# Slot rotation of the gated product in the SwiGLU chunks: PSUM and SBUF placement, and the Vector engine's wait for a free slot

A Trainium2 kernel in raw Bass, reviewed for correctness before it was run.

## The reference

~~~python
import numpy as np
import jax
import jax.numpy as jnp
def _softmax(x, axis=-1):
    return jax.nn.softmax(x, axis=axis)
def _gelu(x):
    return jax.nn.gelu(x, approximate=True)
def _silu(x):
    return jax.nn.silu(x)
def _sigmoid(x):
    return jax.nn.sigmoid(x)
def _layernorm(x, axis=-1, eps=1e-05):
    m = jnp.mean(x, axis=axis, keepdims=True)
    v = jnp.var(x, axis=axis, keepdims=True)
    return (x - m) / jnp.sqrt(v + eps)
def _scatter_add(tgt, idx, src, axis=0):
    return tgt.at[idx].add(src)
def _segment_sum(src, seg, n):
    return jax.ops.segment_sum(src, seg, n)
kernel_name = 'mk_seq_postln_d1_jaxref_r4_0c1eed'
def setup_inputs(seed: int=0):
    np.random.seed(seed)
    _w = jnp.asarray
    def _L0_attn_setup():
        import jax, jax.numpy as jnp
        import numpy as np
        B, T, D = (8, 1024, 256)
        LN_EPS = 1e-05
        def _diagonal_ssm_layer(x, Wd, bd, Wi, bi, gamma, beta):
            decays = jax.nn.sigmoid(jnp.einsum('btd,de->bte', x, Wd) + bd)
            inj = jnp.einsum('btd,de->bte', x, Wi) + bi
            def step(h, di):
                d, i = di
                h = d * h + i
                return (h, h)
            h0 = jnp.zeros((x.shape[0], x.shape[2]), dtype=x.dtype)
            _, states = jax.lax.scan(step, h0, (decays.transpose(1, 0, 2), inj.transpose(1, 0, 2)))
            states = states.transpose(1, 0, 2)
            mean = jnp.mean(states, axis=-1, keepdims=True)
            var = jnp.var(states, axis=-1, keepdims=True)
            normed = (states - mean) * jax.lax.rsqrt(var + LN_EPS) * gamma + beta
            return normed + x
        key = jax.random.key(seed)
        k0, k1, k2 = jax.random.split(key, 3)
        scale = 0.02
        x = jax.random.normal(k0, (B, T, D), dtype=jnp.float32)
        Wd = jax.random.normal(k1, (D, D), dtype=jnp.float32) * scale
        bd = jnp.full((D,), 1.4, dtype=jnp.float32)
        Wi = jax.random.normal(k2, (D, D), dtype=jnp.float32) * scale
        bi = jnp.zeros((D,), dtype=jnp.float32)
        gamma = jnp.ones((D,), dtype=jnp.float32)
        beta = jnp.zeros((D,), dtype=jnp.float32)
        return {'x': x, 'Wd': Wd, 'bd': bd, 'Wi': Wi, 'bi': bi, 'gamma': gamma, 'beta': beta}
    _L0_attn_in = _L0_attn_setup()
    def _L0_ffn_setup():
        import jax, jax.numpy as jnp
        import numpy as np
        E, K = (8, 4)
        B, S, D = (4, 256, 256)
        H = D * 2 * 4 // 3
        def _swiglu(u, w1, w2, w3):
            h = jnp.einsum('...d,hd->...h', u, w1)
            v = jnp.einsum('...d,hd->...h', u, w2)
            return jnp.einsum('...h,dh->...d', jax.nn.sigmoid(h) * h * v, w3)
        key = jax.random.key(seed)
        ks = jax.random.split(key, 9)
        std = 0.02
        return {'x': jax.random.normal(ks[0], (B, S, D), jnp.float32), 'Wg': jax.random.normal(ks[1], (E, D), jnp.float32) * std, 'routing_bias': jnp.zeros((E,), jnp.float32), 'W1': jax.random.normal(ks[2], (E, H, D), jnp.float32) * std, 'W2': jax.random.normal(ks[3], (E, H, D), jnp.float32) * std, 'W3': jax.random.normal(ks[4], (E, D, H), jnp.float32) * std, 'Ws1': jax.random.normal(ks[5], (H, D), jnp.float32) * std, 'Ws2': jax.random.normal(ks[6], (H, D), jnp.float32) * std, 'Ws3': jax.random.normal(ks[7], (D, H), jnp.float32) * std}
    _L0_ffn_in = _L0_ffn_setup()
    _d = {'L0_attn_x': _L0_attn_in['x'], 'L0_attn_Wd': _L0_attn_in['Wd'], 'L0_attn_bd': _L0_attn_in['bd'], 'L0_attn_Wi': _L0_attn_in['Wi'], 'L0_attn_bi': _L0_attn_in['bi'], 'L0_attn_gamma': _L0_attn_in['gamma'], 'L0_attn_beta': _L0_attn_in['beta'], 'L0_ffn_Wg': _L0_ffn_in['Wg'], 'L0_ffn_routing_bias': _L0_ffn_in['routing_bias'], 'L0_ffn_W1': _L0_ffn_in['W1'], 'L0_ffn_W2': _L0_ffn_in['W2'], 'L0_ffn_W3': _L0_ffn_in['W3'], 'L0_ffn_Ws1': _L0_ffn_in['Ws1'], 'L0_ffn_Ws2': _L0_ffn_in['Ws2'], 'L0_ffn_Ws3': _L0_ffn_in['Ws3']}
    _x0 = _d['L0_attn_x']
    _d['L0_attn_x'] = jax.random.normal(jax.random.fold_in(jax.random.key(seed), 1), (2, 2048, 256), dtype=_x0.dtype)
    del _x0
    return _d
def reference(L0_attn_x, L0_attn_Wd, L0_attn_bd, L0_attn_Wi, L0_attn_bi, L0_attn_gamma, L0_attn_beta, L0_ffn_Wg, L0_ffn_routing_bias, L0_ffn_W1, L0_ffn_W2, L0_ffn_W3, L0_ffn_Ws1, L0_ffn_Ws2, L0_ffn_Ws3):
    def _L0_attn_ref(x, Wd, bd, Wi, bi, gamma, beta):
        import jax, jax.numpy as jnp
        import numpy as np
        B, T, D = (8, 1024, 256)
        LN_EPS = 1e-05
        def _diagonal_ssm_layer(x, Wd, bd, Wi, bi, gamma, beta):
            decays = jax.nn.sigmoid(jnp.einsum('btd,de->bte', x, Wd) + bd)
            inj = jnp.einsum('btd,de->bte', x, Wi) + bi
            def step(h, di):
                d, i = di
                h = d * h + i
                return (h, h)
            h0 = jnp.zeros((x.shape[0], x.shape[2]), dtype=x.dtype)
            _, states = jax.lax.scan(step, h0, (decays.transpose(1, 0, 2), inj.transpose(1, 0, 2)))
            states = states.transpose(1, 0, 2)
            mean = jnp.mean(states, axis=-1, keepdims=True)
            var = jnp.var(states, axis=-1, keepdims=True)
            normed = (states - mean) * jax.lax.rsqrt(var + LN_EPS) * gamma + beta
            return normed + x
        return _diagonal_ssm_layer(x, Wd, bd, Wi, bi, gamma, beta)
    def _L0_ffn_ref(x, Wg, routing_bias, W1, W2, W3, Ws1, Ws2, Ws3):
        import jax, jax.numpy as jnp
        import numpy as np
        E, K = (8, 4)
        B, S, D = (4, 256, 256)
        H = D * 2 * 4 // 3
        def _swiglu(u, w1, w2, w3):
            h = jnp.einsum('...d,hd->...h', u, w1)
            v = jnp.einsum('...d,hd->...h', u, w2)
            return jnp.einsum('...h,dh->...d', jax.nn.sigmoid(h) * h * v, w3)
        gate = jnp.einsum('bsd,ed->bse', x, Wg) + routing_bias
        _, top_idx = jax.lax.top_k(gate, K)
        mask = jax.nn.one_hot(top_idx, E, dtype=gate.dtype).sum(-2)
        masked_gate = jnp.where(mask > 0, gate, -jnp.inf)
        probs = jax.nn.softmax(masked_gate, axis=-1)
        weights = probs * mask
        out = _swiglu(x, Ws1, Ws2, Ws3)
        h1 = jnp.einsum('bsd,ehd->ebsh', x, W1)
        h2 = jnp.einsum('bsd,ehd->ebsh', x, W2)
        eo = jnp.einsum('ebsh,edh->ebsd', jax.nn.sigmoid(h1) * h1 * h2, W3)
        out = out + jnp.einsum('ebsd,bse->bsd', eo, weights)
        return out
    x = L0_attn_x
    x = _layernorm(x + _L0_attn_ref(x, L0_attn_Wd, L0_attn_bd, L0_attn_Wi, L0_attn_bi, L0_attn_gamma, L0_attn_beta), axis=-1)
    x = _layernorm(x + _L0_ffn_ref(x, L0_ffn_Wg, L0_ffn_routing_bias, L0_ffn_W1, L0_ffn_W2, L0_ffn_W3, L0_ffn_Ws1, L0_ffn_Ws2, L0_ffn_Ws3), axis=-1)
    return x
_drawn_inputs = setup_inputs
def setup_inputs(seed=0):
    import zlib
    import numpy as np
    out = dict(_drawn_inputs(seed))
    spreads = {'L0_attn_bd': (1.399999976158142, 0.2),
     'L0_attn_bi': (0.0, 0.1),
     'L0_attn_gamma': (1.0, 0.2),
     'L0_attn_beta': (0.0, 0.1),
     'L0_ffn_routing_bias': (0.0, 0.8)}
    factors = {'L0_ffn_Wg': 5.618,
     'L0_ffn_W1': 4.065,
     'L0_ffn_W2': 3.999,
     'L0_ffn_W3': 4.004,
     'L0_ffn_Ws1': 3.615,
     'L0_ffn_Ws2': 3.563,
     'L0_ffn_Ws3': 3.561}
    for name, (base, spread) in spreads.items():
        noise = np.random.default_rng([zlib.crc32(name.encode()), seed]).standard_normal(out[name].shape)
        drawn = base * np.exp(spread * noise) if base else spread * noise
        out[name] = jnp.asarray(drawn.astype(out[name].dtype))
    for name, factor in factors.items():
        out[name] = (out[name] * factor).astype(out[name].dtype)
    return out
~~~

## The kernel before

This version passed the check below.

Parts that the change does not touch are left out, as marked.

~~~python
from contextlib import ExitStack
import numpy as np
import concourse.bass as bass
from concourse import mybir
P = 128
ALU = mybir.AluOpType
ACT = mybir.ActivationFunctionType
F32 = mybir.dt.float32
F16 = mybir.dt.float16
U32 = mybir.dt.uint32
AX_X = mybir.AxisListType.X
I32 = mybir.dt.int32
LN_EPS = 1e-5
TT = 512
JT = TT // P
TB = 256
JB = TB // P
TL = 384
JL = TL // P
XS = 16.0
WS = 64.0
def dims(H, D):
# ... lines 23 to 33 left out
def build(nc, xT, x_tok, small, wpack, out):
    E1 = wpack.shape[0]
    E = E1 - 1
    K = 4
    N, D = x_tok.shape
    B = 2
    H = 682
    FC, REM, KD = dims(H, D)
    NC = FC + 1
    NT = N // P
    NSTEP = N // TT
    AHEAD = 2
    EARLY = NSTEP - AHEAD
    NS = N // TB
    S1 = 9
    SA = S1 * JB // JL
    assert SA * JL == S1 * JB
    S2 = NS - S1
    NR = (K * N // P + 2 * E) // JB
    MW = KD * (2 * FC + 1) * P
    DW = NC * D
    HVS = 4
    SLOTS = 3
    GS = 3
    FLIGHT = 3
    FIELD_BITS = 7
    FIELD = 1 << FIELD_BITS
    R2 = 64
    Q = 32
    QV = REM - Q
    MIXED = [(0, Q + 2 * QV), (R2, R2 + Q)]
    BIG = 32768.0
    GW = E + K
    CHOSEN = 3.0e38
    PAST = -3.0e38
    EARLY_TILES = NT - JT
    EARLY_CHOSEN = 12
    MID_CHOSEN = 24
    OG, OB, OR, OC, OGW = 0, D, 2 * D, 2 * D + E, 2 * D + E + 4
    OGC = OGW + KD * E
    OW = OGC + 2 * KD
    SM = OW + 2 * KD * D
    NG = K * N // P + 2 * E
    LOADS = 16 * JL
    TAIL_BANK = 3
    assert small.shape[1] == SM and KD == 2 and B == 2 and JB == 2 and NG * P < BIG
    assert HVS == 4 and NC == 6
    assert NT < FIELD and NR < FIELD and (NG + 1) * FIELD ** 2 < 1 << 24
    OWN = [[], [0, 1], [2], [3], [4], [5], [6]]
    EXTRA = [0, 2, 2, 3, 2, 0, 0]
    assert OWN[-1]
    assert len(EXTRA) == S2 and sum(EXTRA) == S1 and sorted(sum(OWN, [])) == list(range(S2))
    RW = D + E
    xs = nc.dram_tensor("rows_by_place", [NG * P, RW], F32, kind="Internal").ap()
    xs_values = xs[:, 0:D].bitcast(F16)
    ctx = ExitStack()
    with ctx:
        def sb(name, shape, dt):
            return ctx.enter_context(nc.sbuf_tensor(name, shape, dt))
        def sem(name):
            return ctx.enter_context(nc.semaphore(name))
# ... lines 95 to 112 left out
        XT = B + 1
        xt = [*xt, kt(12)]
        SETW = (MW + DW) // (KD * TT) + 1
# ... lines 116 to 161 left out
        SH = 2
        xb = ([sb(f"xb{n}", [P, 2 * KD, TB], F16) for n in range(2)]
              + [sb(f"xb_odd{n}", [P, 2 * KD, TB], F16) for n in range(2)]
              + [sb(f"xb_tail{n}", [P, 2 * KD, TL], F16) for n in range(2)])
        sil = sb("sil", [P, SLOTS, TL], F32)
        g32 = sb("g32", [P, SLOTS, TL], F32)
        g_hi = sb("g_hi", [P, NC, TL], F16)
        g_lo = sb("g_lo", [P, FC, TL], F16)
        eb = sb("eb", [P, JL, D], F32)
# ... lines 171 to 179 left out
        psA = ctx.enter_context(nc.psum_tensor("psA", [P, 4, 512], F32))
        psB = ctx.enter_context(nc.psum_tensor("psB", [P, 2, 512], F32))
        psC = ctx.enter_context(nc.psum_tensor("psC", [P, 2, 512], F32))
        small_loaded = sem("small_loaded")
        first_half_loaded = sem("first_half_loaded")
        wdi_loaded = [sem(f"wdi_loaded{m}") for m in range(KD)]
        sigmoid_loaded = sem("sigmoid_loaded")
        passed = sem("passed")
        xT_loaded = [sem(f"xT_loaded{b}") for b in range(B + 1)]
        x_loaded = [sem(f"x_loaded{b}") for b in range(B)]
        first_x_loaded = [sem(f"first_x_loaded{b}") for b in range(B)]
        weights_loaded = sem("weights_loaded")
        bases_written = sem("bases_written")
        consts_ready = sem("consts_ready")
        pool_steps = sem("pool_steps")
        convert_steps = sem("convert_steps")
        products_ready = sem("products_ready")
        products_read = sem("products_read")
        table_loaded = sem("table_loaded")
        dve_steps = sem("dve_steps")
        u_filled = [sem(f"u_filled{b}") for b in range(B)]
        residual_ready = sem("residual_ready")
        half_beta_ready = sem("half_beta_ready")
        shared_high_ready = sem("shared_high_ready")
        shared_low_ready = sem("shared_low_ready")
        states_ready = sem("states_ready")
        states_turned = sem("states_turned")
        states_read = sem("states_read")
        moments1_ready = sem("moments1_ready")
        moments2_ready = sem("moments2_ready")
        rstd1_ready = sem("rstd1_ready")
        rstd2_ready = sem("rstd2_ready")
        first_normed = sem("first_normed")
        y_ready = sem("y_ready")
        y_high_ready = sem("y_high_ready")
        y_low_ready = sem("y_low_ready")
        sums_ready = sem("sums_ready")
        centring_steps = sem("centring_steps")
        turned_weights_ready = sem("turned_weights_ready")
        beta_summed = sem("beta_summed")
        beta_part_ready = sem("beta_part_ready")
        parts_summed = sem("parts_summed")
        parts_copied = sem("parts_copied")
        parts_turned = sem("parts_turned")
        parts_ready = sem("parts_ready")
        gate_steps = sem("gate_steps")
        logits_ready = sem("logits_ready")
        shifted_ready = sem("shifted_ready")
        exps_ready = sem("exps_ready")
        early_steps = sem("early_steps")
        route_steps = sem("route_steps")
        mask_ready = sem("mask_ready")
        ranks_ready = sem("ranks_ready")
        blocks_ready = sem("blocks_ready")
        places_ready = sem("places_ready")
        pad_places_ready = sem("pad_places_ready")
        payload_ready = sem("payload_ready")
        scattered = [[sem(f"scattered{k}_{i}") for i in range(FLIGHT if k == 0 else 2)] for k in range(K)]
        pads_written = [sem(f"pads_written{e}") for e in range(E)]
        weight_set_ready = sem("weight_set_ready")
        first_high_ready = sem("first_high_ready")
        first_low_ready = sem("first_low_ready")
        rows_marked = sem("rows_marked")
        sets_free = sem("sets_free")
        xb_loaded = sem("xb_loaded")
        row_weights_loaded = sem("row_weights_loaded")
        spare_filled = sem("spare_filled")
        up_ready = sem("up_ready")
        silu_ready = sem("silu_ready")
        gated_ready = sem("gated_ready")
        gated_high_ready = sem("gated_high_ready")
        high_doubled = sem("high_doubled")
        gated_low_ready = sem("gated_low_ready")
        down_ready = sem("down_ready")
        down_read = sem("down_read")
        rows_stored = sem("rows_stored")
        rows_gathered = [sem(f"rows_gathered{q}") for q in range(GS)]
        lot_ready = sem("lot_ready")
        norm_steps = sem("norm_steps")
        groups_normed = sem("groups_normed")
        last_normed = sem("last_normed")
        pool_moments_ready = sem("pool_moments_ready")
        pool_lot_steps = sem("pool_lot_steps")
        pool_lot_ready = sem("pool_lot_ready")
        out_stored = sem("out_stored")
        def two_groups(rows):
            return rows.rearrange("p j d -> p d j")
        def pair_stats(stats, q):
            return stats[:, JB * q:JB * (q + 1), :].rearrange("p j c -> p (j c)")
        def chunk_bank(c, T):
            return c % HVS if T <= TB else 2 * (c % 2)
        def second_product(c, T):
            bank = chunk_bank(c, T)
            return psA[:, bank, TB:TB + T] if T <= TB else psA[:, bank + 1, 0:T]
        def down_sum(j):
            return psB[:, j, 0:D] if j < JB else psA[:, TAIL_BANK, 0:D]
        def gated_rows(g, c, r, end, T):
            if isinstance(g, int) and g < 2 or c % SLOTS == 0:
                return g32[r:end, c % SLOTS, 0:T]
            return psC[r:end, c % SLOTS - 1, 0:T]
        block = ctx.enter_context(nc.Block())
        gamma = sm[:, OG:OG + D]
        beta = sm[:, OB:OB + D]
        rb = sm[:, OR:OR + E]
        bd = sm[:, OC:OC + 2]
        bi = sm[:, OC + 2:OC + 4]
        wg = sm[:, OGW:OGW + KD * E]
        gamma_cols = sm[:, OGC:OGC + KD]
        beta_cols = sm[:, OGC + KD:OGC + 2 * KD]
        HALF = 2 * KD * P
        wdi = sm[:, OW:SM].rearrange("p (m w k e) -> p m w k e", m=KD, w=2, k=KD)
        NCONST = 15
        WARM = 10
        steps = range(NSTEP)
        MP = MW // 4
        pieces = [(a * MP, MP) for a in range(4)] + [(MW, DW // 2), (MW + DW // 2, DW // 2)]
        UP_PIECES = 4
        def parts_of(w, a, m):
            return [(wa[w][:, i, a:a + m] if a < MW else w3[w][:, i, a - MW:a - MW + m]) for i in range(2)]
        def whole(a, m):
            return m if a + m < MW + DW else m - D
        LOW_ORDER = [*range(0, NSTEP, B), *range(1, NSTEP, B)]
        def low_rank(s):
            return LOW_ORDER.index(s) + 1
        def step_of(n):
            return B * (n % (NT // B) // JT) + n // (NT // B)
        def tok(s):
            return (s % B) * (N // B) + s // B * TT
        def counted(eng, sem_, value):
            eng.wait_ge(sem_, value)
            eng.sem_inc(passed, 1)
        def one_row(ap, t):
            return ap[:, bass.ds(t, 1), :].rearrange("p a d -> p (a d)")
        def one(ap, t):
            return ap[:, bass.ds(t, 1), :].rearrange("p a d -> p (a d)")
        moves_rows = (nc.sync, nc.scalar)
        def expert_row(eng, e):
            word = eng.value_load(blocks[0:1, bass.ds(e, 1)], min_val=1, max_val=(NG + 1) * FIELD ** 2 - 1)
            groups = eng.snap(word & (FIELD - 1), min_val=1, max_val=NT)
            first = eng.snap((word >> FIELD_BITS) & (FIELD - 1), min_val=0, max_val=NR)
            group = eng.snap(word >> (2 * FIELD_BITS), min_val=0, max_val=NG) if eng in moves_rows else None
            return eng.snap(groups >> 1), eng.snap(groups & 1), first, group
        def pair_rows(eng, p):
            if eng in moves_rows:
                return [expert_row(eng, 2 * p + w) for w in range(2)]
            word = eng.value_load(pairs[0:1, bass.ds(p, 1)], min_val=1, max_val=(NT + 1) * FIELD ** 2 - 1)
            first = eng.snap(word & (FIELD - 1), min_val=0, max_val=NR)
            n = [eng.snap((word >> FIELD_BITS) & (FIELD - 1), min_val=1, max_val=NT),
                 eng.snap(word >> (2 * FIELD_BITS), min_val=1, max_val=NT)]
            return [(eng.snap(n[0] >> 1), eng.snap(n[0] & 1), first, None),
                    (eng.snap(n[1] >> 1), eng.snap(n[1] & 1), eng.snap(first + ((n[0] + 1) >> 1)), None)]
        def early_slot(i):
            return 4 + (SA - i) % 2
        def late_slot(i):
            return (i - S1) % 2
        def expert_blocks(eng, w, row, run):
            full, odd, first, group = row
            turns = eng.snap((full + 1) >> 1)
            def rows_from(n):
                return None if group is None else group + JB * n
            with eng.If(full > 0):
                with eng.Fori(0, turns) as i:
                    run(TB, first + 2 * i, rows_from(2 * i), 2 * w)
                    left = eng.snap(full - 2 * i)
                    with eng.If(left > 1):
                        run(TB, first + (2 * i + 1), rows_from(2 * i + 1), 2 * w + 1)
            with eng.If(odd > 0):
                run(TL, eng.snap(first + full), None if group is None else eng.snap(group + JB * full), 4 + w)
        def blocks_until(eng, e):
            full, odd, first, _ = expert_row(eng, e)
            return eng.snap(eng.snap(first + full) + odd)
        FINISH = [[S1 + q for q in OWN[i]] + list(range(sum(EXTRA[:i]), sum(EXTRA[:i + 1]))) for i in range(S2)]
        LOTS = [i for i in range(S2) if FINISH[i]]
        POOL_LOT = len(LOTS) - 2
        ORDER = []
        for i in range(S2):
            ORDER += [q for q in dict.fromkeys([S1 + i] + FINISH[i]) if q not in ORDER]
        assert sorted(ORDER) == list(range(NS))
        def experts(eng, run, first=None):
            with eng.Fori(0, E // 2) as p:
                pair = pair_rows(eng, p)
                for w in range(2):
                    if first:
                        first(2 * p + w)
                    expert_blocks(eng, w, pair[w], lambda T, b, group, slot: run(w, T, b, group, slot))
        @block.sync
        def _(sp):
            def load_wdi(m):
                first = OW + m * HALF if m else OC
                sp.dma_start(sm[:, first:OW + (m + 1) * HALF], small[:, first:OW + (m + 1) * HALF])\
                    .then_inc(wdi_loaded[m], 16)
            load_wdi(0)
            spare = K * N
            def fill_spare():
                sp.wait_ge(consts_ready, NCONST)
                sp.dma_start(xs[spare:NG * P, :].rearrange("(n p) d -> p n d", p=P),
                             zeros[:, :].unsqueeze(1).to_broadcast([P, NG - spare // P, RW])).then_inc(spare_filled, 16)
            def room_for(b):
                if not isinstance(b, int):
                    counted(sp, xb_loaded, LOADS * b)
                    counted(sp, up_ready, NC * (b - 1))
                    return
                if b > 0:
                    sp.wait_ge(xb_loaded, LOADS * b)
                if b > 1:
                    sp.wait_ge(up_ready, NC * (b - 1))
            def load_shared(b, n, J, slot):
                room_for(b)
# ... lines 388 to 428 left out
            def load_rows(T, b, group, slot):
                room_for(SA + b)
                J = T // P
# ... lines 432 to 453 left out
        def _(pool):
# ... lines 455 to 477 left out
            pool.sem_inc(gated_ready, HVS)
            pool.sem_inc(gated_low_ready, SLOTS)
            pool.sem_inc(rows_stored, 16)
            pool.sem_inc(row_weights_loaded, 16)
# ... lines 482 to 694 left out
        def _(act):
# ... lines 696 to 721 left out
            def copy_sums(s):
                act.wait_ge(parts_summed, s + 1)
                if s:
                    act.wait_ge(parts_turned, s)
                act.activation(part_rows[:, :], psC[:, 0, P * (s % B):P * (s % B + 1)], ACT.Identity,
                               bias=beta_part[:, 0:1]).then_inc(parts_copied, 1)
            def copy_parts(s):
# ... lines 729 to 731 left out
                act.activation(parts[:, s % B, :, :],
                               psC[:, 1, P * (s % B):P * (s % B + 1)]
                               .rearrange("p (t q) -> p t q", q=Q)[:, :, 0:2 * E], ACT.Copy).then_inc(parts_ready, 1)
            def shared_high(i):
# ... lines 736 to 740 left out
            def chunk_steps(g, T):
                def silu(c):
                    act.wait_ge(up_ready, NC * g + c + 1)
                    act.wait_ge(gated_ready, NC * g + c + 1 - SLOTS + HVS)
                    n = P if c < FC else R2
                    r0 = 0 if c < FC else R2
                    act.activation(sil[r0:r0 + n, c % SLOTS, 0:T], psA[0:n, chunk_bank(c, T), 0:T], ACT.Silu,
                                   scale=1.0 / (XS * WS)).then_inc(silu_ready, 1)
                def high(c):
                    act.wait_ge(gated_ready, NC * g + c + 1 + HVS)
                    n = P if c < FC else R2
                    act.activation(g_hi[0:n, c, 0:T], gated_rows(g, c, 0, n, T), ACT.Copy).then_inc(gated_high_ready, 1)
                    if c == FC:
                        act.wait_ge(gated_high_ready, NC * g + c + 1)
                        act.activation(g_hi[R2 + Q:P, c, 0:T], g_hi[0:Q, c, 0:T], ACT.Copy).then_inc(high_doubled, 1)
                return silu, high
# ... lines 757 to 759 left out
            act.wait_ge(beta_summed, 1)
            act.activation(beta_part[:, 0:1], psC[:, 1, 3 * P:3 * P + 1], ACT.Copy).then_inc(beta_part_ready, 1)
            act.wait_ge(beta_part_ready, 1)
            copy_sums(0)
# ... lines 764 to 789 left out
            def ffn_block(g, T=TB, beside=None):
                silu, high = chunk_steps(g, T)
                silu(0)
                for c in range(1, NC):
                    if beside:
                        beside(c - 1)
                    silu(c)
                    high(c - 1)
                high(NC - 1)
            def expert_rows(e, T, b, group, slot):
                ffn_block(b + SA, T)
# ... lines 801 to 803 left out
                J = T // P
# ... lines 805 to 841 left out
            BESIDE = 3
# ... lines 843 to 879 left out
        def _(pe):
# ... lines 881 to 918 left out
            def weight_sums(n):
                if n:
                    pe.wait_ge(centring_steps, KD + 1)
                for k in range(KD):
                    rhs = centred[:, k * E:(k + 1) * E] if n else wg[:, k * E:(k + 1) * E]
                    last = pe.matmul(psC[:, 1, 2 * P + n * E:2 * P + (n + 1) * E], ones32[:, :], rhs,
                                     start=(k == 0), stop=(k == KD - 1))
                last.then_inc(sums_ready, 1)
            def beta_sum():
                pe.wait_ge(turned_weights_ready, 1)
                for k in range(KD):
                    for j in range(JT):
                        last = pe.matmul(psC[Q * j:Q * (j + 1), 1, 3 * P:3 * P + 1], turned_weights[:, 0, k, :],
                                         half_beta_cols[:, k:k + 1], start=(k == 0), stop=(k == KD - 1))
                last.then_inc(beta_summed, 1)
            def gate_sums(s):
# ... lines 935 to 937 left out
                for n, src in enumerate((xt[s % XT], st[b])):
                    for k in range(KD):
                        for j in range(JT):
                            last = pe.matmul(psC[Q * j:Q * (j + 1), 0, P * b:P * (b + 1)],
                                             turned_weights[:, n, k, :], src[:, k, j * P:(j + 1) * P],
                                             start=(n == 0 and k == 0), stop=(n == 1 and k == KD - 1))
                last.then_inc(parts_summed, 1)
            def turn_parts(s):
                pe.wait_ge(parts_copied, s + 1)
                if s >= B:
                    pe.wait_ge(parts_ready, s - B + 1)
                pe.transpose(psC[:, 1, P * (s % B):P * (s % B + 1)], part_rows[:, :], ident[:, :])\
                    .then_inc(parts_turned, 1)
            def ranks():
                pe.wait_ge(mask_ready, 1)
                m = mask_h[:, :, :].rearrange("p t e -> p (t e)")
                pe.matmul(psC[:, 1, 0:NT * E], tri[:, :], m, start=True, stop=True)
                pe.matmul(psC[:, 1, NT * E:2 * NT * E], ones[:, :], m, start=True, stop=True).then_inc(ranks_ready, 1)
            def up(w, g, chunks, T=TB, slot=0, beside=None):
                W = wa[w][:, :, :].rearrange("p s (k c n) -> p s k c n", k=KD, n=P)
# ... lines 958 to 964 left out
                for c in chunks:
                    if T <= TB:
                        before = c - 4 if c >= 4 else (c + 4 if c + 4 < NC else c) - NC
                    else:
                        before = c - 2 if c >= 2 else (-1 if c == 0 else TAIL_BANK - NC)
                    pe.wait_ge(gated_ready, NC * g + before + 1 + HVS)
                    if c == (TAIL_BANK if T <= TB else TAIL_BANK // 2):
                        pe.wait_ge(down_read, g + 1)
# ... lines 973 to 978 left out
            def down(w, g, T=TB):
                W3 = w3[w][:, :, :].rearrange("p s (c d) -> p s c d", d=D)
                for c in range(NC):
                    pe.wait_ge(gated_low_ready, NC * g + c + 1 + SLOTS)
                    if c == FC:
                        pe.wait_ge(high_doubled, g + 1)
# ... lines 985 to 993 left out
            def ffn_block(w, g, T=TB, slot=0, between=None, beside=None):
                up(w, g, range(NC), T, slot, beside)
                if between:
                    between()
# ... lines 998 to 1045 left out
            for _ in range(WARM - 1):
                pe.matmul(psC[:, 0, :], ones[:, :], zeros[:, 0:D].bitcast(F16), start=True, stop=True)
            pe.wait_ge(consts_ready, 3)
            pe.wait_ge(wdi_loaded[0], 16)
# ... lines 1050 to 1080 left out
            def read_sizes(c):
# ... lines 1082 to 1087 left out
                if c > 0:
                    read_first(pair_words[0], c - 1)
            assert E // 2 <= NC
            for g in range(2, SA):
                ffn_block(SH, g, TL, early_slot(g), beside=read_sizes if g == SA - 1 else None)
# ... lines 1093 to 1106 left out
        def _(dve):
# ... lines 1108 to 1175 left out
            def shared_low(i):
# ... lines 1177 to 1182 left out
                if full < m:
                    dve.wait_ge(shared_low_ready, i + 1)
                    for r, end in MIXED:
                        dve.tensor_copy(lo[r:end, full:m], hi[r:end, full:m]).then_inc(shared_low_ready, 1)
            def centre_first():
                dve.wait_ge(sums_ready, 1)
                for k in range(KD):
                    c.add(dve.scalar_tensor_tensor(turned_weights[:, 0, k, 0:E], psC[:, 1, 2 * P:2 * P + E], -1.0 / D,
                                                   wg[:, k * E:(k + 1) * E], ALU.mult, ALU.add))
                c.wait()
# ... lines 1193 to 1196 left out
            def centre_second():
# ... lines 1198 to 1200 left out
                for k in range(KD):
                    ins = dve.scalar_tensor_tensor(turned_weights[:, 1, k, E:2 * E], psC[:, 1, 2 * P + E:2 * P + 2 * E],
                                                   -1.0 / D, centred[:, k * E:(k + 1) * E], ALU.mult, ALU.add)
                ins.then_inc(turned_weights_ready, 1)
# ... lines 1205 to 1235 left out
                t.add(dve.reduce_sum(es[:, :], ex[:, :, :], axis=AX_X))
                t.wait()
                t.add(dve.reciprocal(es[:, :], es[:, :]))
                t.wait()
                dve.scalar_tensor_tensor(y_weights, ex[:, :, :], 1.0 / WS,
                                         es[:, :].unsqueeze(2).to_broadcast([P, NT, E]), ALU.mult, ALU.mult)\
                    .then_inc(payload_ready, 1)
            def count():
                dve.wait_ge(mask_ready, 1)
                dve.wait_ge(ranks_ready, 1)
                t.add(dve.tensor_copy(tot[:, :, :], psC[:, 1, NT * E:2 * NT * E].rearrange("p (t e) -> p e t", e=E)))
                t.wait()
                t.add(dve.tensor_tensor_scan(inc[:, :, :].rearrange(flat), seg[:, :, :].rearrange(flat),
                                             tot[:, :, :].rearrange(flat), 0.0, ALU.mult, ALU.add))
                t.wait()
                t.add(dve.tensor_scalar(cnt_i[:, 0, :], inc[:, :, NT - 1], 1.0, P - 1.0, ALU.mult, ALU.add))
                t.wait()
                t.add(dve.tensor_single_scalar(cnt_i[:, 1, :], cnt_i[:, 0, :], P.bit_length() - 1,
                                               ALU.logical_shift_right))
                t.wait()
                t.add(dve.tensor_scalar(ngroup, cnt_i[:, 1, :], float(JB), None, ALU.max))
                t.wait()
                t.add(dve.tensor_tensor_scan(upto, one8[:, :], ngroup, 0.0, ALU.mult, ALU.add))
                t.wait()
                t.add(dve.tensor_tensor(start, upto, ngroup, ALU.subtract))
                t.add(dve.tensor_tensor(inc[:, :, :], tot[:, :, :], inc[:, :, :], ALU.subtract))
                t.wait()
            def block_counts():
                t.add(dve.tensor_copy(cnt_i[:, 2, :], ngroup))
                t.wait()
                t.add(dve.tensor_single_scalar(cnt_i[:, 1, :], cnt_i[:, 2, :], 1, ALU.logical_shift_right))
                t.wait()
                t.add(dve.tensor_copy(nblock, cnt_i[:, 1, :]))
                t.wait()
                t.add(dve.scalar_tensor_tensor(turns, nblock, 2.0 * JB, ngroup, ALU.mult, ALU.subtract))
                t.add(dve.tensor_tensor_scan(b_upto, one8[:, :], nblock, 0.0, ALU.mult, ALU.add))
                t.wait()
                t.add(dve.tensor_tensor(b_upto, b_upto, nblock, ALU.subtract))
            def block_words():
                t.wait()
                both = turns.rearrange("p (q w) -> p q w", w=2)
                t.add(dve.scalar_tensor_tensor(pair_n[:, :], both[:, :, 1], float(FIELD), both[:, :, 0],
                                               ALU.mult, ALU.add))
                t.add(dve.scalar_tensor_tensor(nblock, start, float(FIELD), b_upto, ALU.mult, ALU.add))
                t.wait()
                t.add(dve.scalar_tensor_tensor(pairs[:, :], pair_n[:, :], float(FIELD),
                                               b_upto.rearrange("p (q w) -> p q w", w=2)[:, :, 0],
                                               ALU.mult, ALU.add))
                t.wait()
                dve.scalar_tensor_tensor(blocks[:, :], nblock, float(FIELD), turns, ALU.mult, ALU.add)\
                    .then_inc(blocks_ready, 1)
            def place_keys():
                t.add(dve.scalar_tensor_tensor(inc[:, :, :], start.unsqueeze(2).to_broadcast([P, E, NT]), -float(P),
                                               inc[:, :, :], ALU.mult, ALU.add))
                t.wait()
                t.add(dve.tensor_tensor(key[:, :, :], inc[:, :, :].rearrange("p e t -> p t e"),
                                        psC[:, 1, 0:NT * E].rearrange("p (t e) -> p t e", e=E), ALU.subtract))
                t.wait()
                t.add(dve.scalar_tensor_tensor(key[:, :, :], key[:, :, :], BIG, mask_h[:, :, :], ALU.add, ALU.mult))
                t.wait()
            def largest_keys(lo, hi):
                for n in range(lo, hi):
                    ins = dve.max(top[:, n, :], key[:, n, :])
                t.add(ins)
            def places():
                t.wait()
                dve.tensor_scalar(place[:, :, :], top[:, :, 0:K].rearrange("p t k -> p k t"), -1.0, BIG,
                                  ALU.mult, ALU.add).then_inc(places_ready, 1)
            def pads():
                t.add(dve.scalar_tensor_tensor(tail, start, float(P), cnt_i[:, 0, :], ALU.mult, ALU.add))
                t.add(dve.tensor_scalar(limit, upto, float(P), None, ALU.mult))
                t.wait()
                t.add(dve.scalar_tensor_tensor(pad[:, :, :], tail.unsqueeze(2).to_broadcast([P, E, JB]), 1.0 - P,
                                               iota_r[:, :].unsqueeze(1).to_broadcast([P, E, JB]), ALU.add, ALU.add))
                t.wait()
                t.add(dve.tensor_tensor(past_limit[:, :, :], pad[:, :, :],
                                        limit.unsqueeze(2).to_broadcast([P, E, JB]), ALU.is_ge))
                t.wait()
                dve.scalar_tensor_tensor(pad_at[:, :, :], past_limit[:, :, :], BIG, pad[:, :, :], ALU.mult, ALU.add)\
                    .then_inc(pad_places_ready, 1)
            def first_low(i):
                a, m = pieces[i]
                hi, lo = parts_of(0, a, m)
                dve.wait_ge(first_high_ready, i + 1)
                if i == 0:
                    dve.wait_ge(sets_free, 1)
                full = whole(a, m)
                dve.scalar_tensor_tensor(lo, stage[:, a:a + m], WS, hi, ALU.mult, ALU.subtract)\
                    .then_inc(first_low_ready, 1)
                if full < m:
                    dve.wait_ge(first_low_ready, i + 1)
                    for r, end in MIXED:
                        dve.tensor_copy(lo[r:end, full:m], hi[r:end, full:m]).then_inc(first_low_ready, 1)
            def chunk_steps(g, T):
                def gated(c):
                    dve.wait_ge(gated_low_ready, NC * g + c + 1)
                    dve.wait_ge(silu_ready, NC * g + c + 1)
                    r0, n = (0, P) if c < FC else (R2, R2)
                    src = second_product(c, T) if c < FC else psA[R2:P, chunk_bank(c, T), 0:T]
                    dve.scalar_tensor_tensor(gated_rows(g, c, 0, n, T), src, 1.0 / (XS * WS),
                                             sil[r0:r0 + n, c % SLOTS, 0:T], ALU.mult, ALU.mult).then_inc(gated_ready, 1)
                def low(c):
                    dve.wait_ge(gated_high_ready, NC * g + c + 1)
                    if c < FC:
                        rows = [(g_lo[:, c, 0:T], 0, P)]
                    else:
                        rows = [(g_hi[R2:R2 + Q, c, 0:T], 0, Q), (g_hi[Q:REM, c, 0:T], Q, REM)]
                    for dst, r, end in rows:
                        last = dve.tensor_tensor(dst, gated_rows(g, c, r, end, T), g_hi[r:end, c, 0:T], ALU.subtract)
                    last.then_inc(gated_low_ready, 1)
                return gated, low
            def ffn_block(g, T=TB, beside=None):
                gated, low = chunk_steps(g, T)
                for c in range(NC):
                    gated(c)
                    if beside:
                        beside(c)
                    if c:
                        low(c - 1)
                low(NC - 1)
                if beside:
                    beside(NC)
            gated_first, low_first = chunk_steps(0, TL)
            def add_shared(g, tiles):
                dve.wait_ge(down_ready, g + 1)
                for j, n in enumerate(tiles):
                    ins = dve.scalar_tensor_tensor(one(y, n), down_sum(j), 1.0 / WS, one(y, n), ALU.mult, ALU.add)
                ins.then_inc(down_read, 1)
            t = Tally(dve, dve_steps)
            dve.wait_ge(wdi_loaded[0], 16)
            centre_first()
            centre_second()
            dve.wait_ge(consts_ready, NCONST)
            for s, m in ((0, 0), (0, 1), (1, 0)):
                scan(s, m)
            dve.wait_ge(small_loaded, 16)
            for s in steps:
                first_norm(s)
                if s - 1 in (0, 2):
                    low_rows(s - 1)
                if s + 2 < NSTEP:
                    scan(s + 2, 0)
                if 1 <= s <= len(pieces):
                    shared_low(s - 1)
                if s == EARLY:
                    gated_first(0)
                    gated_first(1)
            early = Tally(dve, early_steps)
            late = Tally(dve, route_steps)
            t = early
            def routed_beside(g):
                def step(c):
                    if g == 1 and c == 0:
                        largest_late()
                        choose(EARLY_CHOSEN, MID_CHOSEN)
                    elif g == 1 and c == 1:
                        choose(MID_CHOSEN, NT)
                        mark_chosen()
                    elif g == 1 and c in (2, 3):
                        low_half(4, c - 2)
                        if c == 3:
                            shift()
                    elif g == 1 and c == 4:
                        count()
                    elif g == 1 and c == NC:
                        place_keys()
                    elif g == 2 and c < 2:
                        largest_keys(c * NT // 2, (c + 1) * NT // 2)
                        if c == 1:
                            places()
                    elif g == 2 and c == 2:
                        weigh()
                    elif g == 2 and c == 4:
                        block_counts()
                    elif g == 2 and c == NC:
                        first_low(0)
                    elif g == 3 and c < 2:
                        low_half(6, c)
                    elif g == 3 and c < 4:
                        low_half(1, c - 2)
                    elif g == 3 and c == 4:
                        block_words()
                    elif g == 3 and c == NC:
                        low_half(3, 0)
                        low_half(3, 1)
                    elif g == 4 and c < 2:
                        low_half(5, c)
                    elif g == 4 and c < 4:
                        low_half(7, c - 2)
                    elif g == 4 and c == 4:
                        pads()
                    elif g == 5 and c < 4:
                        first_low(1 + c)
                    elif g == 5 and c == NC:
                        first_low(5)
                return step
# ... lines 1432 to 1513 left out
def pack(a):
    x = np.asarray(a["L0_attn_x"])
    B, T, D = x.shape
# ... lines 1517 to 1533 left out
    FC, REM, KD = dims(H, D)
# ... lines 1535 to 1550 left out
def kernel(**inputs):
# ... lines 1552 to 1555 left out
    args = [nc.dram_tensor(n, v.shape, mybir.dt.from_np(v.dtype), kind="ExternalInput").ap()
            for n, v in arrays.items()]
    out = nc.dram_tensor("out", arrays["x_tok"].shape, F32, kind="ExternalOutput").ap()
# ... lines 1559 to 1562 left out
~~~

## The change

From block 2 on, the gated product of every hidden chunk goes to PSUM, alternating between the two banks of `psC`, instead of rotating over one SBUF slot of `g32` and the two banks. ScalarE's fp16 rounding and VectorE's residual subtraction then always read the product from PSUM. Blocks 0 and 1 keep the three `g32` slots, because `psC` still serves the routing there. The wait before each gated product is tightened by one, to match a rotation of two slots.

~~~diff
--- before.py
+++ after.py
@@ -273,11 +273,11 @@
             return psA[:, bank, TB:TB + T] if T <= TB else psA[:, bank + 1, 0:T]
         def down_sum(j):
             return psB[:, j, 0:D] if j < JB else psA[:, TAIL_BANK, 0:D]
         def gated_rows(g, c, r, end, T):
-            if isinstance(g, int) and g < 2 or c % SLOTS == 0:
+            if isinstance(g, int) and g < 2:
                 return g32[r:end, c % SLOTS, 0:T]
-            return psC[r:end, c % SLOTS - 1, 0:T]
+            return psC[r:end, c % 2, 0:T]
         block = ctx.enter_context(nc.Block())
         gamma = sm[:, OG:OG + D]
         beta = sm[:, OB:OB + D]
         rb = sm[:, OR:OR + E]
@@ -1327,9 +1327,10 @@
                     for r, end in MIXED:
                         dve.tensor_copy(lo[r:end, full:m], hi[r:end, full:m]).then_inc(first_low_ready, 1)
             def chunk_steps(g, T):
                 def gated(c):
-                    dve.wait_ge(gated_low_ready, NC * g + c + 1)
+                    slots = SLOTS if isinstance(g, int) and g < 2 else 2
+                    dve.wait_ge(gated_low_ready, NC * g + c + 1 + SLOTS - slots)
                     dve.wait_ge(silu_ready, NC * g + c + 1)
                     r0, n = (0, P) if c < FC else (R2, R2)
                     src = second_product(c, T) if c < FC else psA[R2:P, chunk_bank(c, T), 0:T]
                     dve.scalar_tensor_tensor(gated_rows(g, c, 0, n, T), src, 1.0 / (XS * WS),
~~~

## The check

The check is the build for the chip, then a run in the instruction-level simulator with its race detector on. The run must end, and the outputs must be finite and agree with the reference within bounds. The ways it can end:

A. it passes
B. a data race: two accesses to the same memory (SBUF, PSUM or DRAM) that nothing orders, a PSUM bank conflict among them
C. a semaphore race: a wait that different increments can meet, or an increment or clear that is not ordered with a wait and can change what the wait sees
D. deadlock or hang: instructions wait on each other for ever, whether the build finds the cycle, the simulator stops, or the run times out
E. NaN or inf turns up in an output or on the way
F. wrong values: finite, but they differ from the reference by more than the check allows
G. a read of memory that was never written or still holds another tile's data, or an access out of bounds
H. the build refuses the kernel: no space, an operand or instruction that the hardware rules do not allow, or a check of the builder such as low-precision accumulation
I. the chip stops the program with an error

## The review, before the run

**Slot arithmetic.** `gated_low_ready` starts at `SLOTS` = 3 through `pool.sem_inc(gated_low_ready, SLOTS)`. It gains one per `low(c)`, because only `last.then_inc` counts. After `low(c')` of block g it stands at 6g + c' + 4.
- The new wait for g ≥ 2 is 6g + c + 2, which is `low(c-2)`, the last reader of bank `c % 2`.
- NC = 6 is even, so the alternation carries over block edges. `gated(0)` waits for the previous `low(4)` on bank 0, and `gated(1)` for the previous `low(5)` on bank 1.
- For g < 2 the term `SLOTS - slots` is 0, so the wait is unchanged.

**Bank ownership in steady state.** Four pairs could meet in one `psC` bank.
- `gated(c)` writes after `low(c-2)` by the new wait. `low(c-2)` came after ScalarE's `high(c-2)` by `dve.wait_ge(gated_high_ready, NC * g + c + 1)`.
- `high(c)` reads after `gated(c)` by `act.wait_ge(gated_ready, NC * g + c + 1 + HVS)`.
- `low(c)` reads after `high(c)`.
- `high(c)` may run beside `low(c-1)`, and `high(c-1)` beside `gated(c)`. Those are opposite banks.

No two engines can therefore hold one bank unordered. In chunk 5 two subtractions read the bank and only the second increments. The old code relied on the same in-order completion.

**Deadlock.** VectorE issues `gated(c-1)`, `low(c-2)`, `gated(c)`. The awaited increment comes from an instruction already ahead in the same queue, so the wait adds no cross-engine edge that program order did not impose. `high(c-2)` precedes `silu(c)` on ScalarE, so no cycle appears there. `gated_first(0)` and `gated_first(1)` are block 0 and keep three slots.

**Handover from routing to gating.** This deserves the least trust, because bank 0 is now first overwritten at chunk 0 of block 2 (before: chunk 1) and bank 1 at chunk 1 (before: chunk 2).
- Bank 1 last holds the ranks. `count()` reads them at g = 1, c = 4, and `place_keys()` at g = 1, c = NC. Both reads are followed by `t.wait()` before block 2 starts.
- The work beside chunks 0 and 1 of block 2 is `largest_keys` and `places`. These touch `key`, `top` and `place`, not `psC`.
- Bank 0 last holds `gate_sums`, read by `copy_sums`. That leads through `parts_copied`, `turn_parts` and `copy_parts` to the logits and the mask, which `mark_chosen()` completes in block 1.
- The omitted lines could hold another `psC` user. It would have to be active in block 2 before the old first write, or sit in the columns of a bank between the old chunks. No shown line suggests one.

**Agreement of both engines.** ScalarE's `high` and VectorE's `gated` and `low` all go through `gated_rows`. The `isinstance(g, int) and g < 2` test is the same in the function and in the wait. A register g takes the two-slot branch in both.

**Operands.** `gated` reads one PSUM tensor (`psA`) and one SBUF tensor (`sil`), and writes fp32 to `psC`. `low` reads `psC` and `g_hi`. The PSUM page of the Trainium skill allows VectorE one PSUM tensor input and 4-byte writes, and both hold. T is at most 384 in a 512-column bank. Start partitions are unchanged, and chunk 5 still uses bank 1.

**Other consumers.** The waits on `gated_ready` in `up` and `silu`, and on `gated_low_ready` in `down`, still count one increment per chunk. `sil` keeps its three slots. `g32` is merely unused after block 1. The new register wait has the same form as `NC * g + c + 1 - SLOTS + HVS` on ScalarE.

**Uninitialised reads and numerics.** `gated` writes exactly the rows and columns that `high` and `low` then read: 128 rows, or 64 for chunk 5. The values stay fp32, so results should not move.

Chances: A 92%, B 3%, C 1%, D 1%, E 0.5%, F 1%, G 0.5%, H 0.8%, I 0.2%.

Forecast: A

## The result

The version passed the check.

## An earlier try

An earlier version of this change failed with a data race:

~~~text
PsumBankConflict: PSUM bank conflict (core 0): DVE WRITE(psC) and the earlier Activation READ(psC) both use PSUM bank 6, partitions 0-31, and nothing orders them: the earlier instruction is Activation instruction #186 and engine DVE is only synchronized with Activation instructions through #185. Two engines may not access one 2048-byte PSUM bank within the same 32-partition quadrant at the same time, reads included and whether or not their bytes overlap (here partitions 0-127 on Activation and 0-127 on DVE): the bank is one single-ported RAM per partition and the hardware does not arbitrate. On trn2 the NEFF runs to completion and NRT reports TRAINIUM_NC_ERROR_TYPE_PSUM_COLLISION (NRT_EXEC_COMPLETED_WITH_ERR, code 1004), a colliding read can return corrupted data and a colliding Activation or DVE write is mostly dropped; measured for every pairing of a PE write, an Activation read or write and a DVE read or write in one block, clean across quadrants and across banks. Order the two with a semaphore wait, or put them on different banks. (neuron-cc's scheduler fences such pairs, in a pass concourse does not run; Tile serializes the accesses to each PSUM bank.)
[cut]
~~~

From that version to this one:

~~~diff
--- before.py
+++ after.py
@@ -268,23 +268,21 @@
             return stats[:, JB * q:JB * (q + 1), :].rearrange("p j c -> p (j c)")
         def chunk_bank(c, T):
             return c % HVS if T <= TB else 2 * (c % 2)
         def second_product(c, T):
             bank = chunk_bank(c, T)
             return psA[:, bank, TB:TB + T] if T <= TB else psA[:, bank + 1, 0:T]
         def down_sum(j):
             return psB[:, j, 0:D] if j < JB else psA[:, TAIL_BANK, 0:D]
         def gated_rows(g, c, r, end, T):
-            if isinstance(g, int) and g < 2 or c % SLOTS == 0 and T > TB:
+            if isinstance(g, int) and g < 2:
                 return g32[r:end, c % SLOTS, 0:T]
-            if c % SLOTS == 0:
-                return psC[r:end, 0, TB:TB + T]
-            return psC[r:end, c % SLOTS - 1, 0:T]
+            return psC[r:end, c % 2, 0:T]
         block = ctx.enter_context(nc.Block())
         gamma = sm[:, OG:OG + D]
         beta = sm[:, OB:OB + D]
         rb = sm[:, OR:OR + E]
         bd = sm[:, OC:OC + 2]
         bi = sm[:, OC + 2:OC + 4]
         wg = sm[:, OGW:OGW + KD * E]
         gamma_cols = sm[:, OGC:OGC + KD]
         beta_cols = sm[:, OGC + KD:OGC + 2 * KD]
@@ -1324,19 +1322,20 @@
                 full = whole(a, m)
                 dve.scalar_tensor_tensor(lo, stage[:, a:a + m], WS, hi, ALU.mult, ALU.subtract)\
                     .then_inc(first_low_ready, 1)
                 if full < m:
                     dve.wait_ge(first_low_ready, i + 1)
                     for r, end in MIXED:
                         dve.tensor_copy(lo[r:end, full:m], hi[r:end, full:m]).then_inc(first_low_ready, 1)
             def chunk_steps(g, T):
                 def gated(c):
-                    dve.wait_ge(gated_low_ready, NC * g + c + 1 + (1 if c == 0 and T <= TB else 0))
+                    slots = SLOTS if isinstance(g, int) and g < 2 else 2
+                    dve.wait_ge(gated_low_ready, NC * g + c + 1 + SLOTS - slots)
                     dve.wait_ge(silu_ready, NC * g + c + 1)
                     r0, n = (0, P) if c < FC else (R2, R2)
                     src = second_product(c, T) if c < FC else psA[R2:P, chunk_bank(c, T), 0:T]
                     dve.scalar_tensor_tensor(gated_rows(g, c, 0, n, T), src, 1.0 / (XS * WS),
                                              sil[r0:r0 + n, c % SLOTS, 0:T], ALU.mult, ALU.mult).then_inc(gated_ready, 1)
                 def low(c):
                     dve.wait_ge(gated_high_ready, NC * g + c + 1)
                     if c < FC:
                         rows = [(g_lo[:, c, 0:T], 0, P)]
~~~

## Which parts matter

Each of these was run through the same check:

- the change without its part at lines 277 to 279 (from `if isinstance(g, int) and g < 2 or c % SLOTS == 0:`) of the kernel before: passed the check
- the change without its part at lines 1331 to 1331 (from `dve.wait_ge(gated_low_ready, NC * g + c + 1)`) of the kernel before: failed with a data race ("RaceCondition: Single-core race (core 0) / WRITE(psC) without proper synchronization with prior op READ(psC) which is DVE instruction #286, but this WRITE is only synchronized with DVE instructions through #284. / Prior Instruction I-11067 : DVE TensorTensor wait:S[gated_high_ready]>=13 out=[dt.float16@g_lo_set:[[1920, 128], [1, 384]]] in=[dt.float32@psC_set:[[1024, 128], [1, 384]], dt.float16@g_hi_set:[[2304, 128], [1, 384]]] op=AluOpType.subtract  update:S[gated_low_ready]++1")

## Why

**The wait on a two-slot rotation decides the result.** The new mapping puts chunk c of blocks 2 and up in `psC` bank `c % 2`, so `gated(c)` overwrites what `low(c-2)` read.
- `gated_low_ready` starts at 3 (`pool.sem_inc(gated_low_ready, SLOTS)`) and gains one per `low`. After `low(c')` of block g it stands at 6g + c' + 4.
- The wait `NC * g + c + 1 + SLOTS - slots` is 6g + c + 2 for two slots, which is exactly `low(c-2)`.

The run without the wait part shows the slip. The prior instruction is a subtraction that waits `S[gated_high_ready]>=13`. In `dve.wait_ge(gated_high_ready, NC * g + c + 1)`, 13 means g = 2, c = 0, so it is `low(0)` of block 2 reading bank 0.

The next write of that bank is `gated(2)` of block 2. The old wait asks for 12 + 2 + 1 = 15, a value already reached after `low(5)` of block 1. The new wait asks for 16, which `low(0)` itself supplies. `low(0)` stands before `gated(2)` in the same queue, but queue order alone did not satisfy the detector.

**The other part is not needed for safety.** With the old mapping and the new wait the kernel passed. A wait one step stricter than three slots need does no harm, and its increment comes from an instruction already ahead in the queue, so no deadlock follows.

**ScalarE against VectorE in one bank.** On VectorE the order is `gated(c)`, then `low(c-1)`. So `gated(c)` may run while ScalarE still executes `high(c-1)`, and those two must be in different banks.
- `c % 2` does that. At the block edge chunk 5 is in bank 1 and the next chunk 0 in bank 0, because NC is 6.
- By the time `gated(c)` is reached, `low(c-2)` has already waited for `high(c-2)`, the last ScalarE read of that bank.

The earlier try broke this rule. For `T <= TB` it placed chunks with `c % SLOTS == 0` at `psC[r:end, 0, TB:TB + T]` and those with remainder 1 at bank 0 too. `gated(1)` waited only for 6g + 2, which is `low(4)` of the block before, so it could write while `high(0)` read the other half of the bank.

The reported conflict fits: `psA` and `psB` take six banks, so PSUM bank 6 is `psC` bank 0, and both accesses cover partitions 0-127. `gated(4)` beside `high(3)` has the same form; the message does not say which pair it was. Disjoint columns did not help, since the message counts a bank as a whole.

**Handover from routing.** In the lines shown, the routing's last reads of bank 1 are those of `count()` and `place_keys()` in block 1, each followed by `t.wait()` before block 2. Bank 0 is released through the chain from `copy_sums` to the mask. Its middle lines are left out, so the passing run is the support there.

**Not settled.** An odd NC would break the alternation at the block edge; not run. The blocks per expert depend on the routing of the inputs used, so other block counts are not run either.

## On a chip

The simulator pass does not show how the two engines' accesses to `psC` fall in time on a chip; the PSUM page of the Trainium skill says the hardware neither arbitrates nor stalls, so the semaphore order read from the code has to carry the safety there. Whether a chip would corrupt data in the version with the old wait, where a VectorE write follows its own unfenced read, is shown by nothing above.

## The review in hindsight

The forecast was right. The step that decided it was the slot count: "After `low(c')` of block g it stands at 6g + c' + 4", hence the new wait is `low(c-2)`, the last reader of bank `c % 2`. The run without the wait part fails at exactly the pair that this count protects.

The second useful step was to list which instructions may overlap: "`high(c-1)` beside `gated(c)`", found to be in opposite banks. That is the pair that shared a bank in the earlier try.

The review gave the handover from routing the least trust and said openly that omitted lines could hold another user of `psC`. The passing run turned up no conflict there. No real flaw shows in the argument. It could have added that the two parts are not equal in weight: the mapping needs the wait, while the wait is harmless without the mapping.

## What to carry to other kernels

When a rotation loses a slot, recompute every wait that frees a slot from the semaphore's starting value, and check that it names the last reader of the slot being overwritten; program order on the same engine did not satisfy the race detector here. When buffers move into PSUM, count banks and not columns: list which instructions of two engines may overlap and put those in different banks. Check the block edge as well, where the chunk count has to keep the alternation going.
